# A change to a kernel

A Trainium2 kernel in Tile for eight cores. Each change is traced through the code before it is run; then its result is given, and at the end why.

## The inputs

From the reference program:

~~~python
kernel_name = 'mk_adaln_ffn_d1_seqx_r4_5d9366'
~~~

The reference program's inputs, by name, type and shape, before any split over the cores:

~~~text
x: bfloat16 [8, 256, 256]
cond_256: bfloat16 [8, 64]
L0_cond_q_right: bfloat16 [4, 64]
L0_cond_spectral_gate: bfloat16 [1, 1, 1, 64]
L0_ffn_router_w: bfloat16 [256, 8]
L0_ffn_router_b: bfloat16 [8]
L0_ffn_w1: bfloat16 [8, 256, 2048]
L0_ffn_b1: bfloat16 [8, 2048]
L0_ffn_w2: bfloat16 [8, 1024, 256]
L0_ffn_b2: bfloat16 [8, 256]
~~~

## The kernel

This version passes the check below.

~~~python
import ml_dtypes
import numpy as np
import concourse.bass as bass
import concourse.tile as tile
from concourse import mybir
BF = mybir.dt.bfloat16
F16 = mybir.dt.float16
F32 = mybir.dt.float32
I32 = mybir.dt.int32
ALU = mybir.AluOpType
ACTF = mybir.ActivationFunctionType
AX = mybir.AxisListType
CAPS = (32, 64)
SERVED = 32
GROUPS = [list(range(8))]
CORES = ("core_a", "core_b", "hbm")
def input_shard_spec():
    return {
        "x": (CORES, None, None),
    }
def _quaternion_table():
    left = [[(0, 1), (1, -1), (2, -1), (3, -1)],
            [(1, 1), (0, 1), (3, -1), (2, 1)],
            [(2, 1), (3, 1), (0, 1), (1, -1)],
            [(3, 1), (2, -1), (1, 1), (0, 1)]]
    right = [[(0, 1), (1, -1), (2, -1), (3, -1)],
             [(1, 1), (0, 1), (3, 1), (2, -1)],
             [(2, 1), (3, -1), (0, 1), (1, 1)],
             [(3, 1), (2, 1), (1, -1), (0, 1)]]
    conj = [1, -1, -1, -1]
    t = np.zeros((13, 2, 37), np.float32)
    for jj in range(2):
        for i in range(4):
            for a in range(4):
                q, s = left[i][a]
                t[q, jj, i * 4 + a] = s
        for jt in range(2):
            for a in range(4):
                q, s = right[a][2 * jt + jj]
                t[8 + q, jj, 16 + jt * 4 + a] = s * conj[q]
        t[12, jj, 24] = 1
        for r in range(8):
            t[r, jj, 25 + r] = 1
        for r in range(4):
            t[8 + r, jj, 33 + r] = 1
    return t.reshape(13, 74).astype(ml_dtypes.bfloat16)
def _serve_overflow(tc, ins, sb, ps, xr, oh, pos, over, rev, ones, ident, res):
    nc = tc.nc
    w1, b1, w2, b2 = (ins["L0_ffn_" + n] for n in ("w1", "b1", "w2", "b2"))
    w1v = w1.rearrange("e (k p) f -> p e k f", p=128)
    n_ = SERVED
    loose = dict(channel_multiplier=0, allow_small_or_imprecise_dtypes=True)
    lim = sb.tile([128, 2, 8], F32, name="o_lim")
    for t in range(2):
        nc.gpsimd.iota(lim[:, t, :], [[256, 8]], base=CAPS[t], **loose)
    slot = sb.tile([128, n_], F32, name="o_slot")
    nc.gpsimd.iota(slot[:], [[1, n_]], base=0, **loose)
    steps = sb.tile([1, 8, 8], F32, name="o_steps")
    nc.gpsimd.iota(steps[:], [[0, 8], [n_, 8]], base=0, **loose)
    base = sb.tile([1, 8], F32, name="o_base")
    nc.gpsimd.iota(base[:], [[256, 8]], base=CAPS[0], **loose)
    for t in range(2):
        nc.vector.scalar_tensor_tensor(lim[:, t, :], lim[:, t, :], pos[:, t:t + 1], oh[:, t, :],
                                       op0=ALU.is_le, op1=ALU.mult)
    beyond = sb.tile([128, 2], F32, name="o_beyond")
    nc.vector.reduce_max(beyond[:], lim[:], axis=AX.X)
    posx = sb.tile([128, 2], F32, name="o_posx")
    nc.vector.scalar_tensor_tensor(posx[:], pos[:], 1.0, beyond[:], op0=ALU.add, op1=ALU.mult)
    nc.vector.tensor_scalar_add(posx[:], posx[:], -1.0)
    ov = sb.tile([1, 8], F32, name="o_ov")
    nc.vector.tensor_tensor(ov[:], over[:, 0, :], over[:, 1, :], op=ALU.max)
    rem = sb.tile([1, 8], F32, name="o_rem")
    nc.vector.tensor_scalar_add(rem[:], over[:, 1, :], float(CAPS[1] - CAPS[0]))
    nc.vector.scalar_tensor_tensor(rem[:], ov[:], 0.0, rem[:], op0=ALU.is_gt, op1=ALU.mult)
    nc.vector.tensor_tensor(steps[:], rem[:].unsqueeze(2).to_broadcast([1, 8, 8]), steps[:], op=ALU.is_gt)
    n_steps = sb.tile([1, 1], F32, name="o_n")
    nc.vector.reduce_sum(n_steps[:], steps[:].rearrange("p e i -> p (e i)"), axis=AX.X)
    n_int = sb.tile([1, 1], I32, name="o_ni")
    nc.vector.tensor_copy(n_int[:], n_steps[:])
    top = sb.tile([1, 1], F32, name="o_top")
    hit = sb.tile([1, 8], F32, name="o_hit")
    mine = sb.tile([1, 8], F32, name="o_mine")
    eid = sb.tile([1, 1], I32, name="o_eid")
    off = sb.tile([1, 8], F32, name="o_off8")
    offb = sb.tile([1, 1], BF, name="o_offb")
    offs = sb.tile([128, 1], F32, name="o_off")
    posd = sb.tile([128, 2], F32, name="o_posd")
    go = sb.tile([128, 2, n_], BF, name="o_g")
    got = sb.tile([n_, 2, 128], BF, name="o_gt")
    xg = sb.tile([128, 2, n_], BF, name="o_xg")
    a1 = [sb.tile([128, 2, 512], BF, name=f"o_w1{i}") for i in range(4)]
    a2 = sb.tile([128, 8, 256], BF, name="o_w2")
    c1 = sb.tile([16, 128], BF, name="o_b1r")
    c2 = sb.tile([1, 256], BF, name="o_b2r")
    bias = sb.tile([128, 16], F32, name="o_b1")
    sig = sb.tile([128, 8, n_], BF, name="o_sg")
    h = sb.tile([128, 8, n_], BF, name="o_h")
    ysb = sb.tile([n_, 256], BF, name="o_y")
    count = nc.values_load(n_int[0:1, 0:1], min_val=0, max_val=64)
    with tc.For_i(0, count) as _:
        nc.vector.reduce_max(top[:], rem[:], axis=AX.X)
        nc.vector.scalar_tensor_tensor(hit[:], rem[:], top[:], rev[0:1, 0, :], op0=ALU.is_ge, op1=ALU.mult)
        nc.vector.reduce_max(top[:], hit[:], axis=AX.X)
        nc.vector.tensor_scalar(eid[:], top[:], -1.0, 8.0, op0=ALU.mult, op1=ALU.add)
        nc.vector.tensor_scalar(mine[:], rev[0:1, 0, :], top[:], None, op0=ALU.is_equal)
        nc.vector.tensor_tensor(off[:], mine[:], base[:], op=ALU.mult)
        nc.vector.reduce_max(offb[:], off[:], axis=AX.X)
        nc.vector.scalar_tensor_tensor(rem[:], mine[:], float(-n_), rem[:], op0=ALU.mult, op1=ALU.add)
        nc.vector.scalar_tensor_tensor(base[:], mine[:], float(n_), base[:], op0=ALU.mult, op1=ALU.add)
        e = nc.values_load(eid[0:1, 0:1], engines=[mybir.EngineType.SP], min_val=0, max_val=7)
        for q in range(2):
            for i in (1, 0):
                f0 = i * 1024 + q * 512
                nc.sync.dma_start(a1[2 * q + i][:], w1v[:, bass.ds(e, 1), :, f0:f0 + 512])
            if q == 0:
                nc.sync.dma_start(c1[:], b1[bass.ds(e, 1), :].rearrange("o (j p) -> (o j) p", p=128))
                nc.sync.dma_start(c2[:], b2[bass.ds(e, 1), :])
        nc.sync.dma_start(a2[:], w2[bass.ds(e, 1), :, :].rearrange("o (j p) d -> p (o j) d", p=128))
        op_ = ps.tile([128, 1], F32, tag="b", name="o_op")
        nc.tensor.matmul(op_[:], ones[0:1, 0:128], offb[:], start=True, stop=True)
        nc.vector.tensor_copy(offs[:], op_[:])
        nc.vector.tensor_scalar(posd[:], posx[:], offs[:], None, op0=ALU.subtract)
        for t in range(2):
            nc.vector.tensor_scalar(go[:, t, :], slot[:], posd[:, t:t + 1], None, op0=ALU.is_equal)
        xp = ps.tile([128, 2, n_], F32, tag="b", name="o_xp")
        for d in range(2):
            for t in range(2):
                nc.tensor.matmul(xp[:, d, :], xr[:, t, d * 128:(d + 1) * 128], go[:, t, :],
                                 start=(d == 0 and t == 0), stop=(d == 1 and t == 1))
        nc.vector.tensor_copy(xg[:], xp[:])
        gp = ps.tile([n_, 2, 128], BF, tag="b", name="o_gp")
        for t in range(2):
            nc.tensor.transpose(gp[:, t, :], go[:, t, :], ident[:])
        nc.scalar.copy(got[:], gp[:])
        bp = ps.tile([128, 16], F32, tag="b", name="o_bp")
        nc.tensor.matmul(bp[:], c1[:], ident[0:16, 0:16], start=True, stop=True)
        nc.vector.tensor_copy(bias[:], bp[:])
        for q in range(2):
            hp = ps.tile([128, 4, 2, n_], F32, tag="b", name="o_hp")
            for j in range(4):
                for i in (1, 0):
                    for d in range(2):
                        nc.tensor.matmul(hp[:, j, i, :], a1[2 * q + i][:, d, j * 128:(j + 1) * 128],
                                         xg[:, d, :], start=(j == 0 and i == 1 and d == 0),
                                         stop=(j == 3 and i == 0 and d == 1))
            for j in range(4):
                k = 4 * q + j
                nc.scalar.activation(sig[:, k, :], hp[:, j, 1, :], ACTF.Sigmoid, bias=bias[:, 8 + k:9 + k])
            for j in range(4):
                k = 4 * q + j
                nc.vector.scalar_tensor_tensor(h[:, k, :], hp[:, j, 0, :], bias[:, k:k + 1], sig[:, k, :],
                                               op0=ALU.add, op1=ALU.mult)
        yp = ps.tile([n_, 256], F32, tag="b", name="o_yp")
        nc.tensor.matmul(yp[:], ones[0:1, 0:n_], c2[:], start=True, stop=False)
        for j in range(8):
            nc.tensor.matmul(yp[:], h[:, j, :], a2[:, j, :], start=False, stop=(j == 7))
        nc.scalar.copy(ysb[:], yp[:])
        rp = ps.tile([128, 2, 256], F32, tag="b", name="o_rp")
        for t in range(2):
            nc.tensor.matmul(rp[:, t, :], got[:, t, :], ysb[:], start=(t == 0), stop=(t == 1))
        nc.vector.tensor_tensor(res[:], rp[:], res[:], op=ALU.add)
def kernel(tc, ins, outs):
    nc = tc.nc
    ins = {k: v[tuple(slice(None) for _ in v.shape)] for k, v in ins.items()}
    x, out = ins["x"], outs[0][:, :, :]
    cond, qr, spectral = ins["cond_256"], ins["L0_cond_q_right"], ins["L0_cond_spectral_gate"]
    rw, rb = ins["L0_ffn_router_w"], ins["L0_ffn_router_b"]
    w1, b1, w2, b2 = (ins["L0_ffn_" + n] for n in ("w1", "b1", "w2", "b2"))
    pid = nc.sync.partition_id()
    table = nc.inline_tensor(_quaternion_table(), name="quat_table")
    with (
        tc.sbuf_pool(name="sb", bufs=1) as sb,
        tc.sbuf_pool(name="hp", bufs=6) as hp,
        tc.psum_pool(name="ps", bufs=4) as ps,
        tc.psum_pool(name="psy", bufs=1) as psy,
        tc.manual_schedule(),
    ):
        gs = sb.tile([13, 64], BF, name="gs")
        nc.gpsimd.dma_start(gs[12:13, :], spectral.rearrange("a b c d -> (a b c) d"))
        rwt = sb.tile([64, 4, 8], BF, name="rwt")
        rwv = rw.rearrange("(i c) e -> c i e", c=64)
        nc.gpsimd.dma_start(rwt[:], rwv)
        st = sb.tile([13, 2, 37], BF, name="st")
        nc.scalar.dma_start(st[:], table[:, :].rearrange("r (j c) -> r j c", j=2))
        nc.sync.dma_start(gs[0:8, :], cond[:, :])
        nc.sync.dma_start(gs[8:12, :], qr[:, :])
        xn = sb.tile([128, 2, 256], BF, name="xn")
        nc.scalar.dma_start(xn[:], x[0].rearrange("(p two) d -> p two d", two=2))
        rbt = sb.tile([1, 8], BF, name="rbt")
        nc.scalar.dma_start(rbt[:], rb.unsqueeze(0))
        nc.scalar.preload_act_table(ACTF.Sigmoid)
        w1t = sb.tile([128, 2, 2048], BF, name="w1t")
        w1v = w1.rearrange("e (k p) f -> p e k f", p=128)
        for k in range(2):
            nc.sync.dma_start(w1t[:, k, :], w1v[:, bass.ds(pid, 1), k, :])
        b1r = sb.tile([16, 128], BF, name="b1r")
        nc.sync.dma_start(b1r[:], b1[bass.ds(pid, 1), :].rearrange("o (j p) -> (o j) p", p=128))
        b2r = sb.tile([1, 256], BF, name="b2r")
        nc.sync.dma_start(b2r[:], b2[bass.ds(pid, 1), :])
        w2t = sb.tile([128, 8, 256], BF, name="w2t")
        nc.sync.dma_start(w2t[:], w2[bass.ds(pid, 1), :, :].rearrange("o (j p) d -> p (o j) d", p=128))
        ident = sb.tile([128, 128], BF, name="ident")
        nc.gpsimd.memset(ident[:], 1.0)
        nc.gpsimd.affine_select(
            out=ident[:], in_=ident[:], compare_op=ALU.is_equal, fill=0.0, base=0,
            pattern=[[1, 128]], channel_multiplier=-1,
        )
        tri = sb.tile([128, 128], BF, name="tri")
        nc.gpsimd.memset(tri[:], 1.0)
        nc.gpsimd.affine_select(
            out=tri[:], in_=tri[:], compare_op=ALU.is_gt, fill=0.0, base=0,
            pattern=[[1, 128]], channel_multiplier=-1,
        )
        rev = sb.tile([128, 2, 8], F32, name="rev")
        nc.gpsimd.iota(rev[:], [[0, 2], [-1, 8]], base=8, channel_multiplier=0,
                       allow_small_or_imprecise_dtypes=True)
        erow = sb.tile([1, 2, 8], BF, name="erow")
        nc.gpsimd.iota(erow[:], [[0, 2], [256, 8]], base=0, channel_multiplier=0,
                       allow_small_or_imprecise_dtypes=True)
        wtab = sb.tile([128, 512], F16, name="wtab")
        nc.gpsimd.iota(wtab[:], [[16, 4], [256, 8], [1, 16]], base=0, channel_multiplier=0,
                       allow_small_or_imprecise_dtypes=True)
        res = sb.tile([128, 2, 256], F32, name="res")
        ones = sb.tile([128, 512], BF, name="ones")
        nc.vector.memset(ones[:], 1.0)
        caps = sb.tile([1, 2, 8], F32, name="caps")
        nc.vector.memset(caps[:, 0, :], float(CAPS[0]))
        nc.vector.memset(caps[:, 1, :], float(CAPS[1]))
        half = sb.tile([128, 2], F32, name="half")
        nc.vector.memset(half[:], -0.5)
        bits = sb.tile([128, 2, 8], F32, name="bits")
        for e in range(8):
            nc.vector.memset(bits[:, :, e:e + 1], float(2 ** (7 - e)))
        i2 = sb.tile([128, 64], BF, name="i2")
        nc.vector.tensor_add(i2[:], ident[:, 0:64], ident[:, 64:128])
        yb = [psy.tile([128, 512], F32, name=f"yb{i}") for i in range(4)]
        def keep_warm(n, cols=512):
            for _ in range(n):
                nc.tensor.matmul(yb[3][:, 0:cols], ones[:, 0:128], ones[:, 0:cols], start=True, stop=True)
        keep_warm(4)
        keep_warm(1, 256)
        qp = ps.tile([128, 37], F32, tag="b", name="qp")
        nc.tensor.matmul(qp[0:64, :], gs[:], st[:, 0, :], start=True, stop=True)
        nc.tensor.matmul(qp[64:128, :], gs[:], st[:, 1, :], start=True, stop=True)
        keep_warm(1)
        rwp = ps.tile([128, 4, 8], F32, tag="b", name="rwp")
        for p in (0, 64):
            nc.tensor.matmul(rwp[p:p + 64], ident[0:64, 0:64], rwt[:], start=True, stop=True)
        keep_warm(1, 256)
        xt = sb.tile([128, 2, 2, 128], BF, name="xt")
        xtp = ps.tile([128, 2, 2, 128], BF, tag="b", name="xtp")
        for t in range(2):
            for d in range(2):
                nc.tensor.transpose(xtp[:, t, d, :], xn[:, t, d * 128:(d + 1) * 128], ident[:])
        q = sb.tile([128, 37], F32, name="q")
        nc.vector.tensor_copy(q[:], qp[:])
        sq = sb.tile([128, 12], F32, name="sq")
        nrm = sb.tile([128, 2], F32, name="nrm")
        for i, (a, b) in enumerate(((25, 33), (33, 37))):
            nc.vector.tensor_tensor_reduce(sq[:, a - 25:b - 25], q[:, a:b], q[:, a:b], 1.0, 1e-8,
                                           ALU.mult, ALU.add, nrm[:, i:i + 1])
        rs = sb.tile([128, 2], F32, name="rs")
        nc.gpsimd.tensor_tensor(rs[:], nrm[:], half[:], op=ALU.pow)
        pm = sb.tile([128, 2, 4, 4], F32, name="pm")
        nc.vector.tensor_tensor(
            pm[:],
            q[:, 0:16].rearrange("p (i a) -> p i a", i=4).unsqueeze(1).to_broadcast([128, 2, 4, 4]),
            q[:, 16:24].rearrange("p (t a) -> p t a", t=2).unsqueeze(2).to_broadcast([128, 2, 4, 4]),
            op=ALU.mult,
        )
        rwg = sb.tile([128, 4, 8], F32, name="rwg")
        nc.vector.tensor_scalar(rwg[:], rwp[:], q[:, 24:25], None, op0=ALU.mult)
        m = sb.tile([128, 2, 4], F32, name="m")
        nc.vector.reduce_sum(m[:], pm[:], axis=AX.X)
        rot = sb.tile([128, 8, 64], BF, name="rot")
        mf = m[:].rearrange("p t i -> p (t i)")
        nc.gpsimd.tensor_tensor(
            rot[:], mf.unsqueeze(2).to_broadcast([128, 8, 64]),
            i2[:].unsqueeze(1).to_broadcast([128, 8, 64]), op=ALU.mult)
        for t in range(2):
            nc.scalar.copy(xt[:, t], xtp[:, t])
        wp = sb.tile([128, 2, 8, 4], F32, name="wp")
        nc.vector.tensor_tensor(
            wp[:],
            rwg[:].rearrange("p i e -> p e i").unsqueeze(1).to_broadcast([128, 2, 8, 4]),
            m[:].unsqueeze(2).to_broadcast([128, 2, 8, 4]),
            op=ALU.mult,
        )
        wr = sb.tile([128, 2, 8], F32, name="wr")
        nc.vector.reduce_sum(wr[:], wp[:], axis=AX.X)
        scg = sb.tile([128, 2], F32, name="scg")
        nc.vector.tensor_scalar(scg[:, 1:2], rs[:, 0:1], rs[:, 1:2], q[:, 24:25], op0=ALU.mult, op1=ALU.mult)
        wrh = sb.tile([128, 2, 2, 8], BF, name="wrh")
        nc.vector.tensor_scalar(wrh[:, 0], wr[:], rs[:, 0:1], rs[:, 1:2], op0=ALU.mult, op1=ALU.mult)
        nc.vector.tensor_tensor(scg[:, 0:1], rs[:, 0:1], rs[:, 1:2], op=ALU.mult)
        xts = sb.tile([128, 2, 2, 128], BF, name="xts")
        for t in range(2):
            nc.scalar.activation(xts[:, t], xtp[:, t], ACTF.Copy, scale=scg[:, 1:2])
        nc.vector.scalar_tensor_tensor(wrh[:, 1], wr[:], scg[:, 0:1], wrh[:, 0], op0=ALU.mult,
                                       op1=ALU.subtract)
        rotv = rot[:].rearrange("p (t i) c -> p t (i c)", t=2)
        lg = ps.tile([128, 2, 8], F32, tag="b", name="lg")
        nc.tensor.matmul(lg[:, 0, :], ones[0:1, 0:128], rbt[:], start=True, stop=False)
        nc.tensor.matmul(lg[:, 1, :], ones[0:1, 0:128], rbt[:], start=False, stop=False)
        keep_warm(1, 384)
        for h in range(2):
            for t in range(2):
                for d in range(2):
                    nc.tensor.matmul(lg[:, t, :], xt[:, t, d, :], wrh[:, h, d, :],
                                     start=False, stop=(t == 1 and d == 1 and h == 1))
        rk = ps.tile([128, 2, 8], F32, tag="b", name="rk")
        nc.tensor.matmul(rk[:].rearrange("p t e -> p (t e)"), ones[0:1, 0:128],
                         erow[:].rearrange("p t e -> p (t e)"), start=True, stop=False)
        xr = sb.tile([128, 2, 256], BF, name="xr")
        for t in range(2):
            xrp = ps.tile([128, 256], F32, tag="b", name="xrp")
            for d in range(2):
                nc.tensor.matmul(xrp[:], xts[:, t, d, :], rotv[:, d, :], start=(d == 0), stop=(d == 1))
            nc.scalar.copy(xr[:, t, :], xrp[:])
        keep_warm(1)
        mx = sb.tile([128, 2], F32, name="mx")
        nc.vector.reduce_max(mx[:], lg[:], axis=AX.X)
        hit = sb.tile([128, 2, 8], F32, name="hit")
        hits = sb.tile([128, 2], F32, name="hits")
        for t in range(2):
            nc.vector.scalar_tensor_tensor(hit[:, t, :], lg[:, t, :], mx[:, t:t + 1], bits[:, t, :],
                                           op0=ALU.is_ge, op1=ALU.mult, accum_out=hits[:, t:t + 1])
        oh = sb.tile([128, 2, 8], BF, name="oh")
        nc.vector.scalar_tensor_tensor(oh[:], hit[:], 2.0, hits[:].unsqueeze(2).to_broadcast([128, 2, 8]),
                                       op0=ALU.mult, op1=ALU.is_gt)
        nc.tensor.matmul(rk[:].rearrange("p t e -> p (t e)"), tri[:],
                         oh[:].rearrange("p t e -> p (t e)"), start=False, stop=False)
        nc.tensor.matmul(rk[:, 1, :], ones[:, 0:128], oh[:, 0, :], start=False, stop=True)
        cnt = ps.tile([128, 2, 8], F32, tag="b", name="cnt")
        for c, t in ((0, 0), (1, 0), (1, 1)):
            nc.tensor.matmul(cnt[:, c, :], ones[:, 0:128], oh[:, t, :], start=(c == 0), stop=(t == 1))
        keep_warm(2)
        sel = sb.tile([128, 2, 8], F32, name="sel")
        pos = sb.tile([128, 2], F32, name="pos")
        for t in range(2):
            nc.vector.tensor_tensor_reduce(sel[:, t, :], rk[:, t, :], oh[:, t, :], 1.0, 0.0,
                                           ALU.mult, ALU.add, pos[:, t:t + 1])
        g = sb.tile([128, 2, 512], BF, name="g")
        for t, c0, c1 in ((0, 0, 256), (1, 0, 256), (1, 256, 512)):
            nc.vector.tensor_scalar(g[:, t, c0:c1], wtab[:, c0:c1], pos[:, t:t + 1], None,
                                    op0=ALU.is_equal)
        over = sb.tile([1, 2, 8], F32, name="over")
        nc.vector.tensor_tensor(over[:], cnt[0:1], caps[:], op=ALU.subtract)
        flag = sb.tile([1, 1], I32, name="flag")
        nc.vector.reduce_max(flag[:], over[:].rearrange("p t e -> p (t e)"), axis=AX.X)
        nc.gpsimd.tensor_copy(res[:], xn[:])
        xs = [sb.tile([128, 8, w], BF, name=f"xs{w}") for w in (64, 66)]
        xin = [sb.tile([128, 8, w], BF, name=f"xin{w}") for w in (64, 66)]
        nc.scalar.copy(xs[1][:, :, 64:66], cnt[:, 1, :].unsqueeze(2).to_broadcast([128, 8, 2]))
        yi = [sb.tile([128, 2, 256], BF, name=f"yi{i}") for i in range(2)]
        ys = [sb.tile([128, 2, 256], BF, name=f"ys{i}") for i in range(2)]
        ob = [sb.tile([128, 256], BF, name=f"ob{t}") for t in range(2)]
        every = [sb.tile([128, 8, 256], BF, name=f"every{t}") for t in range(2)]
        with tc.collective(
            replica_groups=GROUPS,
            shared_outs=[a[:] for a in (*xin, *yi, *every)], sems=9,
        ) as cc:
            def dispatch(ph):
                inc = cc.remote_dma_broadcast_einops(
                    xin[ph][:], xs[ph][:], remote_sem=cc.sems[ph], rearrange="R p S f -> S p R f")
                cc.wait_inc(cc.sems[ph], inc, acquire=[xin[ph][:]])
            xgp = [ps.tile([128, 256], F32, tag="b", name="xgp") for d in range(2)]
            for t in range(2):
                for d in range(2):
                    nc.tensor.matmul(xgp[d][:], xr[:, t, d * 128:(d + 1) * 128], g[:, t, 0:256],
                                     start=(t == 0), stop=(t == 1))
            for d in range(2):
                nc.tensor.matmul(yb[d][:, 0:256], xr[:, 1, d * 128:(d + 1) * 128], g[:, 1, 256:512],
                                 start=True, stop=True)
            for ph in range(2):
                for d in range(2):
                    dst = xs[ph][:, :, d * 32:(d + 1) * 32].rearrange("p e (n r) -> p n e r", n=2)
                    src = (yb if ph else xgp)[d][:, 0:256].rearrange("p (n e r) -> p n e r", n=2, e=8)
                    if d == 1:
                        nc.scalar.copy(dst, src)
                    else:
                        nc.vector.tensor_copy(dst, src)
                dispatch(ph)
            overflow = nc.values_load(flag[0:1, 0:1], min_val=-64, max_val=256)
            with tc.If(overflow > 0):
                _serve_overflow(tc, ins, sb, ps, xr, oh, pos, over, rev, ones, ident, res)
            b1p = ps.tile([128, 16], F32, tag="b", name="b1p")
            nc.tensor.matmul(b1p[:], b1r[:], ident[0:16, 0:16], start=True, stop=True)
            b1c = sb.tile([128, 16], F32, name="b1c")
            nc.vector.tensor_copy(b1c[:], b1p[:])
            gt = sb.tile([128, 4, 2, 128], BF, name="gt")
            def transpose_g(t):
                gtp = ps.tile([128, 4, 128], BF, tag="b", name="gtp")
                for n in range(2 + 2 * t):
                    nc.tensor.transpose(gtp[:, n, :], g[:, t, n * 128:(n + 1) * 128], ident[:])
                nc.scalar.copy(gt[:, 0:2 + 2 * t, t, :], gtp[:, 0:2 + 2 * t, :])
            def init_y(ph):
                for n in range(2):
                    nc.tensor.matmul(yb[2 * ph + n][:, 0:256], ones[0:1, 0:128], b2r[:],
                                     start=True, stop=False)
            init_y(0)
            transpose_g(0)
            transpose_g(1)
            hb = [ps.tile([128, 2, 32, 8], F32, tag="b", name=f"hb{i}") for i in range(4)]
            hs = {}
            wide = sb.tile([1, 2], F32, name="wide")
            width = sb.tile([1, 1], I32, name="width")
            shapes = [nc.tensor.shape_register(i) for i in range(2)]
            def measure():
                nc.vector.reduce_max(wide[:, 0:1], xin[1][0:1, :, 64], axis=AX.X)
                nc.vector.tensor_scalar(wide[:, 1:2], wide[:, 0:1], -32.0, 1.0, op0=ALU.add, op1=ALU.max)
                nc.vector.tensor_scalar(width[:], wide[:, 1:2], 32.0, None, op0=ALU.min)
            def set_width():
                w = nc.values_load(width[0:1, 0:1], engines=[mybir.EngineType.PE], min_val=1, max_val=32)
                nc.tensor.move_shape(shapes, [[(1, w), (66, 8)], [(8, w), (1, 8)]])
            def ffn1(ph, j):
                hp_ = hb[j % 4]
                for i, ag in enumerate((1, 0)):
                    for d in range(2):
                        w = w1t[:, d, ag * 1024 + j * 128: ag * 1024 + (j + 1) * 128]
                        src, dst = xin[ph][:, :, d * 32:(d + 1) * 32].rearrange("p k r -> p r k"), hp_[:, i]
                        if ph == 1:
                            src, dst = src.shape_from_register(shapes[0]), dst.shape_from_register(shapes[1])
                        nc.tensor.matmul(dst, w, src, start=(i == 0 and d == 0), stop=(i == 1 and d == 1))
            def gate(ph, j):
                sig = hp.tile([128, 32, 8], BF, tag="sg", name="sg")
                nc.scalar.activation(sig[:], hb[j % 4][:, 0], ACTF.Sigmoid, bias=b1c[:, 8 + j:9 + j])
                return sig
            def apply(ph, j, sig):
                h = hp.tile([128, 32, 8], BF, tag="h", name="h")
                nc.vector.scalar_tensor_tensor(h[:], hb[j % 4][:, 1], b1c[:, j:j + 1], sig[:],
                                               op0=ALU.add, op1=ALU.mult)
                hs[ph, j] = h
            def glu(ph, j):
                apply(ph, j, gate(ph, j))
            def ffn2(ph, j):
                h = hs.pop((ph, j))
                for n in range(2):
                    nc.tensor.matmul(yb[2 * ph + n][:, 0:256], h[:, n * 16:(n + 1) * 16, :], w2t[:, j, :],
                                     start=False, stop=(j == 7))
            def give_back(ph):
                nc.vector.tensor_copy(ys[ph][:, 0, :], yb[2 * ph][:, 0:256])
                nc.scalar.copy(ys[ph][:, 1, :], yb[2 * ph + 1][:, 0:256])
                inc = cc.remote_dma_broadcast_einops(
                    yi[ph][:], ys[ph][:], remote_sem=cc.sems[2 + ph],
                    rearrange="R (r S) n d -> S (R r) n d")
                cc.wait_inc(cc.sems[2 + ph], inc, acquire=[yi[ph][:]])
            ov = out.rearrange("b (p t) d -> t p b d", t=2)
            ops = []
            def combine(t, n0, n1):
                if n0 == 0:
                    ops.append(yb[t][:, 256:512])
                for n in range(n0, n1):
                    nc.tensor.matmul(ops[t], gt[:, n, t, :], yi[n // 2][:, n % 2, :],
                                     start=(n == 0), stop=(n == 1 + 2 * t))
            sent = {}
            def finish(t, pieces):
                nc.vector.tensor_tensor(ob[t][:], ops[t], res[:, t, :], op=ALU.add)
                for k in range(pieces):
                    part = slice(k * 128 // pieces, (k + 1) * 128 // pieces)
                    sem = cc.sems[4 + t + k]
                    inc = cc.remote_dma_broadcast_einops(
                        every[t][part], ob[t][part], remote_sem=sem, repeat="R p f -> S p R f")
                    sent.setdefault(t, []).append((sem, inc, part))
            def store(t, p0, p1, queue):
                queue.dma_start(ov[t][p0:p1], every[t][p0:p1])
            def arrive(t, queues=()):
                for i, (sem, inc, part) in enumerate(sent[t]):
                    cc.wait_inc(sem, inc, acquire=[every[t][part]])
                    if queues:
                        store(t, part.start, part.stop, queues[i])
            for j in range(8):
                ffn1(0, j)
                glu(0, j)
                if j == 2:
                    init_y(1)
                    measure()
                if j == 6:
                    set_width()
                if j >= 2:
                    ffn2(0, j - 2)
            ffn1(1, 0)
            glu(1, 0)
            ffn2(0, 6)
            ffn1(1, 1)
            sig = gate(1, 1)
            ffn2(0, 7)
            give_back(0)
            apply(1, 1, sig)
            ffn1(1, 2)
            glu(1, 2)
            ffn2(1, 0)
            ffn1(1, 3)
            glu(1, 3)
            ffn2(1, 1)
            ffn1(1, 4)
            glu(1, 4)
            ffn2(1, 2)
            combine(0, 0, 2)
            finish(0, 1)
            ffn1(1, 5)
            glu(1, 5)
            ffn1(1, 6)
            glu(1, 6)
            ffn1(1, 7)
            glu(1, 7)
            for j in range(3, 7):
                ffn2(1, j)
            combine(1, 0, 2)
            ffn2(1, 7)
            give_back(1)
            arrive(0)
            store(0, 0, 64, nc.scalar)
            for _ in range(10):
                nc.tensor.matmul(hb[0][:, 0].rearrange("p r k -> p (r k)"), ones[:, 0:128], ones[:, 0:256],
                                 start=True, stop=True)
            combine(1, 2, 4)
            finish(1, 4)
            store(0, 64, 128, nc.gpsimd)
            arrive(1, (nc.sync, nc.scalar, nc.sync, nc.scalar))
~~~

## The check

Each version is built for the chip and then run in the instruction-level simulator with its race detector on. The run must end, and the outputs must be finite and agree with the reference within bounds. A version can fail by a data race, a semaphore race, a deadlock, NaN or inf, wrong values, a read of memory that it has not written, or a refusal by the build. The simulator fills memory that was never written with NaN and refuses most reads of bytes that still belong to an earlier tile. Tile gives a tile its slot at its first write; tiles of one tag take their slots in the order in which the code first writes them, while other ready work may be reordered; a deadlock over slots is found when the kernel is built.

## Change 1, to the kernel above

~~~diff
--- before.py
+++ after.py
@@ -44,7 +44,7 @@
         for r in range(4):
             t[8 + r, jj, 33 + r] = 1
     return t.reshape(13, 74).astype(ml_dtypes.bfloat16)
-def _serve_overflow(tc, ins, sb, ps, xr, oh, pos, over, rev, ones, ident, res):
+def _serve_overflow(tc, ins, sb, banks, xr, oh, pos, over, rev, ones, ident, res):
     nc = tc.nc
     w1, b1, w2, b2 = (ins["L0_ffn_" + n] for n in ("w1", "b1", "w2", "b2"))
     w1v = w1.rearrange("e (k p) f -> p e k f", p=128)
@@ -116,27 +116,27 @@
                 nc.sync.dma_start(c1[:], b1[bass.ds(e, 1), :].rearrange("o (j p) -> (o j) p", p=128))
                 nc.sync.dma_start(c2[:], b2[bass.ds(e, 1), :])
         nc.sync.dma_start(a2[:], w2[bass.ds(e, 1), :, :].rearrange("o (j p) d -> p (o j) d", p=128))
-        op_ = ps.tile([128, 1], F32, tag="b", name="o_op")
-        nc.tensor.matmul(op_[:], ones[0:1, 0:128], offb[:], start=True, stop=True)
-        nc.vector.tensor_copy(offs[:], op_[:])
+        op_ = banks[0][:, 0:1]
+        nc.tensor.matmul(op_, ones[0:1, 0:128], offb[:], start=True, stop=True)
+        nc.vector.tensor_copy(offs[:], op_)
         nc.vector.tensor_scalar(posd[:], posx[:], offs[:], None, op0=ALU.subtract)
         for t in range(2):
             nc.vector.tensor_scalar(go[:, t, :], slot[:], posd[:, t:t + 1], None, op0=ALU.is_equal)
-        xp = ps.tile([128, 2, n_], F32, tag="b", name="o_xp")
+        xp = banks[1][:, 0:2 * n_].rearrange("p (d n) -> p d n", d=2)
         for d in range(2):
             for t in range(2):
                 nc.tensor.matmul(xp[:, d, :], xr[:, t, d * 128:(d + 1) * 128], go[:, t, :],
                                  start=(d == 0 and t == 0), stop=(d == 1 and t == 1))
-        nc.vector.tensor_copy(xg[:], xp[:])
-        gp = ps.tile([n_, 2, 128], BF, tag="b", name="o_gp")
-        for t in range(2):
-            nc.tensor.transpose(gp[:, t, :], go[:, t, :], ident[:])
-        nc.scalar.copy(got[:], gp[:])
-        bp = ps.tile([128, 16], F32, tag="b", name="o_bp")
-        nc.tensor.matmul(bp[:], c1[:], ident[0:16, 0:16], start=True, stop=True)
-        nc.vector.tensor_copy(bias[:], bp[:])
+        nc.vector.tensor_copy(xg[:], xp)
+        gp = banks[0][0:n_, 0:256].rearrange("p (t c) -> p t c", t=2)
+        for t in range(2):
+            nc.tensor.matmul(gp[:, t, :], go[:, t, :], ident[:], start=(t == 0), stop=(t == 1))
+        nc.scalar.copy(got[:], gp)
+        bp = banks[1][:, 0:16]
+        nc.tensor.matmul(bp, c1[:], ident[0:16, 0:16], start=True, stop=True)
+        nc.vector.tensor_copy(bias[:], bp)
         for q in range(2):
-            hp = ps.tile([128, 4, 2, n_], F32, tag="b", name="o_hp")
+            hp = banks[q][:, 0:8 * n_].rearrange("p (j i n) -> p j i n", j=4, i=2)
             for j in range(4):
                 for i in (1, 0):
                     for d in range(2):
@@ -150,15 +150,15 @@
                 k = 4 * q + j
                 nc.vector.scalar_tensor_tensor(h[:, k, :], hp[:, j, 0, :], bias[:, k:k + 1], sig[:, k, :],
                                                op0=ALU.add, op1=ALU.mult)
-        yp = ps.tile([n_, 256], F32, tag="b", name="o_yp")
-        nc.tensor.matmul(yp[:], ones[0:1, 0:n_], c2[:], start=True, stop=False)
+        yp = banks[0][0:n_, 0:256]
+        nc.tensor.matmul(yp, ones[0:1, 0:n_], c2[:], start=True, stop=False)
         for j in range(8):
-            nc.tensor.matmul(yp[:], h[:, j, :], a2[:, j, :], start=False, stop=(j == 7))
-        nc.scalar.copy(ysb[:], yp[:])
-        rp = ps.tile([128, 2, 256], F32, tag="b", name="o_rp")
+            nc.tensor.matmul(yp, h[:, j, :], a2[:, j, :], start=False, stop=(j == 7))
+        nc.scalar.copy(ysb[:], yp)
+        rp = banks[1][:].rearrange("p (t d) -> p t d", t=2)
         for t in range(2):
             nc.tensor.matmul(rp[:, t, :], got[:, t, :], ysb[:], start=(t == 0), stop=(t == 1))
-        nc.vector.tensor_tensor(res[:], rp[:], res[:], op=ALU.add)
+        nc.vector.tensor_tensor(res[:], rp, res[:], op=ALU.add)
 def kernel(tc, ins, outs):
     nc = tc.nc
     ins = {k: v[tuple(slice(None) for _ in v.shape)] for k, v in ins.items()}
@@ -170,7 +170,7 @@
     table = nc.inline_tensor(_quaternion_table(), name="quat_table")
     with (
         tc.sbuf_pool(name="sb", bufs=1) as sb,
-        tc.sbuf_pool(name="hp", bufs=6) as hp,
+        tc.sbuf_pool(name="hp", bufs=7) as hp,
         tc.psum_pool(name="ps", bufs=4) as ps,
         tc.psum_pool(name="psy", bufs=1) as psy,
         tc.manual_schedule(),
@@ -242,11 +242,10 @@
         qp = ps.tile([128, 37], F32, tag="b", name="qp")
         nc.tensor.matmul(qp[0:64, :], gs[:], st[:, 0, :], start=True, stop=True)
         nc.tensor.matmul(qp[64:128, :], gs[:], st[:, 1, :], start=True, stop=True)
-        keep_warm(1)
+        keep_warm(1, 320)
         rwp = ps.tile([128, 4, 8], F32, tag="b", name="rwp")
         for p in (0, 64):
             nc.tensor.matmul(rwp[p:p + 64], ident[0:64, 0:64], rwt[:], start=True, stop=True)
-        keep_warm(1, 256)
         xt = sb.tile([128, 2, 2, 128], BF, name="xt")
         xtp = ps.tile([128, 2, 2, 128], BF, tag="b", name="xtp")
         for t in range(2):
@@ -286,13 +285,13 @@
             m[:].unsqueeze(2).to_broadcast([128, 2, 8, 4]),
             op=ALU.mult,
         )
+        scg = sb.tile([128, 2], F32, name="scg")
+        nc.vector.tensor_tensor(scg[:, 0:1], rs[:, 0:1], rs[:, 1:2], op=ALU.mult)
         wr = sb.tile([128, 2, 8], F32, name="wr")
         nc.vector.reduce_sum(wr[:], wp[:], axis=AX.X)
-        scg = sb.tile([128, 2], F32, name="scg")
-        nc.vector.tensor_scalar(scg[:, 1:2], rs[:, 0:1], rs[:, 1:2], q[:, 24:25], op0=ALU.mult, op1=ALU.mult)
+        nc.vector.tensor_tensor(scg[:, 1:2], scg[:, 0:1], q[:, 24:25], op=ALU.mult)
         wrh = sb.tile([128, 2, 2, 8], BF, name="wrh")
-        nc.vector.tensor_scalar(wrh[:, 0], wr[:], rs[:, 0:1], rs[:, 1:2], op0=ALU.mult, op1=ALU.mult)
-        nc.vector.tensor_tensor(scg[:, 0:1], rs[:, 0:1], rs[:, 1:2], op=ALU.mult)
+        nc.vector.tensor_scalar(wrh[:, 0], wr[:], scg[:, 0:1], None, op0=ALU.mult)
         xts = sb.tile([128, 2, 2, 128], BF, name="xts")
         for t in range(2):
             nc.scalar.activation(xts[:, t], xtp[:, t], ACTF.Copy, scale=scg[:, 1:2])
@@ -302,7 +301,7 @@
         lg = ps.tile([128, 2, 8], F32, tag="b", name="lg")
         nc.tensor.matmul(lg[:, 0, :], ones[0:1, 0:128], rbt[:], start=True, stop=False)
         nc.tensor.matmul(lg[:, 1, :], ones[0:1, 0:128], rbt[:], start=False, stop=False)
-        keep_warm(1, 384)
+        keep_warm(1)
         for h in range(2):
             for t in range(2):
                 for d in range(2):
@@ -381,26 +380,26 @@
                     else:
                         nc.vector.tensor_copy(dst, src)
                 dispatch(ph)
-            overflow = nc.values_load(flag[0:1, 0:1], min_val=-64, max_val=256)
-            with tc.If(overflow > 0):
-                _serve_overflow(tc, ins, sb, ps, xr, oh, pos, over, rev, ones, ident, res)
             b1p = ps.tile([128, 16], F32, tag="b", name="b1p")
             nc.tensor.matmul(b1p[:], b1r[:], ident[0:16, 0:16], start=True, stop=True)
-            b1c = sb.tile([128, 16], F32, name="b1c")
-            nc.vector.tensor_copy(b1c[:], b1p[:])
-            gt = sb.tile([128, 4, 2, 128], BF, name="gt")
-            def transpose_g(t):
-                gtp = ps.tile([128, 4, 128], BF, tag="b", name="gtp")
+            gtp = ps.tile([128, 6, 128], BF, tag="b", name="gtp")
+            for t in range(2):
                 for n in range(2 + 2 * t):
-                    nc.tensor.transpose(gtp[:, n, :], g[:, t, n * 128:(n + 1) * 128], ident[:])
-                nc.scalar.copy(gt[:, 0:2 + 2 * t, t, :], gtp[:, 0:2 + 2 * t, :])
+                    nc.tensor.transpose(gtp[:, 2 * t + n, :], g[:, t, n * 128:(n + 1) * 128], ident[:])
             def init_y(ph):
                 for n in range(2):
                     nc.tensor.matmul(yb[2 * ph + n][:, 0:256], ones[0:1, 0:128], b2r[:],
                                      start=True, stop=False)
+            init_y(1)
+            banks = [ps.tile([128, 512], F32, tag="b", name="bank") for _ in range(2)]
+            overflow = nc.values_load(flag[0:1, 0:1], min_val=-64, max_val=256)
+            with tc.If(overflow > 0):
+                _serve_overflow(tc, ins, sb, banks, xr, oh, pos, over, rev, ones, ident, res)
             init_y(0)
-            transpose_g(0)
-            transpose_g(1)
+            b1c = sb.tile([128, 16], F32, name="b1c")
+            nc.vector.tensor_copy(b1c[:], b1p[:])
+            gt = sb.tile([128, 6, 128], BF, name="gt")
+            nc.scalar.copy(gt[:], gtp[:])
             hb = [ps.tile([128, 2, 32, 8], F32, tag="b", name=f"hb{i}") for i in range(4)]
             hs = {}
             wide = sb.tile([1, 2], F32, name="wide")
@@ -451,7 +450,7 @@
                 if n0 == 0:
                     ops.append(yb[t][:, 256:512])
                 for n in range(n0, n1):
-                    nc.tensor.matmul(ops[t], gt[:, n, t, :], yi[n // 2][:, n % 2, :],
+                    nc.tensor.matmul(ops[t], gt[:, 2 * t + n, :], yi[n // 2][:, n % 2, :],
                                      start=(n == 0), stop=(n == 1 + 2 * t))
             sent = {}
             def finish(t, pieces):
@@ -462,18 +461,14 @@
                     inc = cc.remote_dma_broadcast_einops(
                         every[t][part], ob[t][part], remote_sem=sem, repeat="R p f -> S p R f")
                     sent.setdefault(t, []).append((sem, inc, part))
-            def store(t, p0, p1, queue):
-                queue.dma_start(ov[t][p0:p1], every[t][p0:p1])
-            def arrive(t, queues=()):
-                for i, (sem, inc, part) in enumerate(sent[t]):
+            def arrive(t, queues):
+                for (sem, inc, part), queue in zip(sent[t], queues):
                     cc.wait_inc(sem, inc, acquire=[every[t][part]])
-                    if queues:
-                        store(t, part.start, part.stop, queues[i])
+                    queue.dma_start(ov[t][part], every[t][part])
             for j in range(8):
                 ffn1(0, j)
                 glu(0, j)
                 if j == 2:
-                    init_y(1)
                     measure()
                 if j == 6:
                     set_width()
@@ -489,32 +484,29 @@
             apply(1, 1, sig)
             ffn1(1, 2)
             glu(1, 2)
-            ffn2(1, 0)
             ffn1(1, 3)
             glu(1, 3)
-            ffn2(1, 1)
+            ffn2(1, 0)
             ffn1(1, 4)
             glu(1, 4)
-            ffn2(1, 2)
+            ffn2(1, 1)
+            ffn1(1, 5)
             combine(0, 0, 2)
             finish(0, 1)
-            ffn1(1, 5)
             glu(1, 5)
             ffn1(1, 6)
             glu(1, 6)
             ffn1(1, 7)
             glu(1, 7)
-            for j in range(3, 7):
+            for j in range(2, 7):
                 ffn2(1, j)
             combine(1, 0, 2)
             ffn2(1, 7)
             give_back(1)
-            arrive(0)
-            store(0, 0, 64, nc.scalar)
+            arrive(0, (nc.sync,))
             for _ in range(10):
                 nc.tensor.matmul(hb[0][:, 0].rearrange("p r k -> p (r k)"), ones[:, 0:128], ones[:, 0:256],
                                  start=True, stop=True)
             combine(1, 2, 4)
             finish(1, 4)
-            store(0, 64, 128, nc.gpsimd)
             arrive(1, (nc.sync, nc.scalar, nc.sync, nc.scalar))
~~~

### Trace

1. Hunks in order.
- `_serve_overflow`: the parameter `ps` becomes `banks`. Seven "b" tiles become views of two [128, 512] F32 tiles, and the two transposes become F32 matmuls.
- Pool `hp`: 6 to 7 buffers for tags `sg` and `h`.
- `keep_warm`: widths and counts change, all on `yb[3]`.
- `scg`: column 0 is computed first; column 1 and `wrh[:, 0]` derive from it.
- Before the `If`: `b1p`, one `gtp` [128, 6, 128], `init_y(1)` and `banks`. After it: `init_y(0)`, `b1c` and `gt` [128, 6, 128].
- `combine`: index `2 * t + n`. `store` is folded into `arrive`.
- Tail order: `ffn2(1, ·)` is moved, `combine(0)` follows `ffn1(1, 5)`, and the out-half for t=0 is stored once on `nc.sync`.

2. Names inside `_serve_overflow`. The old body used `ps` for `op_`, `xp`, `gp`, `bp`, `hp`, `yp` and `rp`. All seven are replaced, so no undefined `ps` remains. Views: `2 * n_` = 64 columns for `xp`; 256 for `gp` on 32 partitions; 16 for `bp`; `8 * n_` = 256 = 4·2·32 for `hp`; 256 for `yp`; 512 = 2·256 for `rp`. Each fits one 2 KiB bank.

3. Is `gp` right as a matmul? `nc.tensor.matmul(gp[:, t, :], go[:, t, :], ident[:], start=(t == 0), stop=(t == 1))` computes `go.T @ ident`, with shape [32, 128] in F32. The values are 0 or 1, so the BF copy into `got` is exact. With t=0 the written-bits of the bank's quadrant 0 are cleared. With t=1 columns 128:256 have clear bits, so it overwrites although `start` is false; that is the `first_mm` rule on the Trainium skill's "PSUM — Partial Sum Buffer" page. Correct.

4. Does sharing two banks leave stale sums or clobber live data? One trip on bank 0:
- `op_` starts a group, and is read into `offs`.
- `gp` starts, and is read into `got`.
- `hp` for q=0 starts at j=0, i=1, d=0. It is read by the sigmoids and by the `h` writes.
- `yp` starts with the bias row on partitions 0:32, adds eight products, and is read into `ysb`.

Bank 1: `xp`, `bp`, `hp` for q=1, `rp`. Each group's first matmul has `start` and covers the quadrants that the group uses. No two groups are open in one bank at once: `xp` is closed before `bp`, and `hp` q=1 closes before `rp`. The next user of each bank writes the same tile, so Tile orders it behind the reader. ScalarE and VectorE reads of `hp` fall in one tile, whose same-bank accesses Tile serializes. Second and last trips begin again with `op_` having `start=True`. Nothing stale survives.

5. Do the slots of tag "b" run out? There are four. Before the `If` the live order ends with `rk`, `cnt`, `xgp`, `xgp`. Then:
- `b1p` takes the first freed: `rk` ends with the `pos` reductions, which `g` needs anyway.
- `gtp` follows `cnt`, whose last readers are `over` and `nc.scalar.copy(xs[1][:, :, 64:66], ...)`, both earlier in the code.
- The two `bank` tiles follow the `xgp` tiles, whose readers are the `ph = 0` copies, also earlier.

So four are live: `b1p`, `gtp`, `bank`, `bank`. Inside the `If` no other "b" tile is asked for. That count is exact and would break if a third were needed; the old body's seven tiles were removed, which closes it.

6. Can `hb` then deadlock? `hb[0]` to `hb[3]` need all four slots. `b1p` is released by `nc.vector.tensor_copy(b1c[:], b1p[:])` and `gtp` by `nc.scalar.copy(gt[:], gtp[:])`, both after the `If` and before `ffn1(0, 0)`. Neither depends on PE work after `hb`. The banks' last accesses are inside the `If`. No cycle.

7. The banks are declared outside the `If` but first written inside its `For_i`. Does that place a slot wait wrongly? The slot comes at the first write. The earlier owners, the `xgp` tiles, are read before the `If`. In the old version the "b" tiles were also first written in the loop, and `top`, declared outside the loop, is first written inside it. How a release is emitted for a tile declared outside an `If` is not printed; it remains the uncertain point, with no printed line turning it into a fault.

8. `init_y(1)` before the `If`. It writes `yb[2]` and `yb[3]` columns 0:256 with `start=True`. Is anything later clearing those bits or overwriting? All `keep_warm` calls on `yb[3]` come earlier on PE, and matmuls complete in program order. `combine` uses `ops` in `yb[0]` and `yb[1]`. The overflow body touches only `banks`. The closing warm matmuls use `hb[0]`. So the bias stays until `ffn2(1, 0)`. `b2r` is filled by its DMA, which Tile orders. `init_y(0)` stays after the `yb[0]`, `yb[1]` copies of phase 1.

9. `gtp`: 6·128·2 = 1536 bytes, one bank. Transposes for t=0 fill indices 0, 1; t=1, n=0..3 fill 2..5. Unit-step even runs that start on a 4-byte boundary, as these do, keep each element at its address. `g[:, 0, 0:256]` and `g[:, 1, 0:512]` are written earlier. All six blocks are written before the full copy. `combine` reads `gt[:, 2 * t + n, :]`: t=0 gives 0, 1; t=1 gives 2..5. The indices agree.

10. `scg`. `nc.vector.tensor_tensor(scg[:, 0:1], ...)` comes before its uses in `scg[:, 1:2]` and `wrh[:, 0]`. `rs` comes from GpSimd and `q` from VectorE, both earlier. `wr * (rs0*rs1)` differs from `(wr*rs0)*rs1` by FP32 rounding, and `wrh[:, 1]` still holds the remainder of the same product `wr * scg[:, 0:1]`. Selection could move only on near-ties.

11. Tail order. `ffn2(1, j)` runs for 0, 1, then 2..6, then 7: each once, the last with `stop`. Live `h` tiles at `apply(1, 7)`: j = 2..7, six, within seven buffers. Growth is 512 bytes per tag, negligible. `ffn1(1, 5)` rewrites `hb[1]` after `apply(1, 1)`; `ffn1(1, 6)` rewrites `hb[2]` after `glu(1, 2)`. `finish(0, 1)` on VectorE precedes `apply(1, 5)`; it needs `combine(0, 0, 2)`, which needs `yi[0]` from every core's earlier `give_back(0)`. That send does not depend on phase-1 glu 5, so no cross-core cycle forms.

12. Semaphores and stores. Indices remain `4 + t + k`: 4 for t=0, 5..8 for t=1, of 9. `arrive(0, (nc.sync,))` zips one entry, waits on `sems[4]` acquiring `every[0][0:128]`, then stores all 128 rows, which replaces both removed halves. `arrive(1, ...)` has four parts and four queues. Every row is stored once, after its wait. The sync store for t=0 waits only on sends made before it on every core.

13. Weighing. Groups, slots, indices and waits all close. The riskiest new access is the reuse of `banks` in the conditional loop under an exactly full tag; the per-group `start=True` and the absence of any other "b" tile in the `If` close it. The unprinted release handling of step 7 and the rounding of step 10 leave a small remainder. The forecast is a pass.

Verdict before the run: it passes the check (chance of passing: 83 in 100).

### Result

The version passed the check.

## Why change 1 passed

A near version deadlocked:

~~~text
concourse.bass_interp.DeadlockException: Deadlock detected!
Tile o_op_427 (needed by I-326, BassTileConditionalBlock from kernel.py::395) is waiting for a slot of tag 'b' of pool 'ps' (bufs=4); only 2 of that tag's slots are held (by b1p_301, gtp_303), but this control-flow block can't start until as many are free as its body uses.
If the tiles on a line above must be live at the same time, raise bufs= for their tag or give some of them another tag.
Core 0, ins I-511, InstMatmult from kernel.py::391 deadlocked waiting for instruction I-326, BassTileConditionalBlock from kernel.py::395 to start in instruction I-511
[cut]
~~~

From that version to this one:

~~~diff
--- before.py
+++ after.py
@@ -45,5 +45,5 @@
             t[8 + r, jj, 33 + r] = 1
     return t.reshape(13, 74).astype(ml_dtypes.bfloat16)
-def _serve_overflow(tc, ins, sb, ps, xr, oh, pos, over, rev, ones, ident, res):
+def _serve_overflow(tc, ins, sb, banks, xr, oh, pos, over, rev, ones, ident, res):
     nc = tc.nc
     w1, b1, w2, b2 = (ins["L0_ffn_" + n] for n in ("w1", "b1", "w2", "b2"))
@@ -117,25 +117,25 @@
                 nc.sync.dma_start(c2[:], b2[bass.ds(e, 1), :])
         nc.sync.dma_start(a2[:], w2[bass.ds(e, 1), :, :].rearrange("o (j p) d -> p (o j) d", p=128))
-        op_ = ps.tile([128, 1], F32, tag="b", name="o_op")
-        nc.tensor.matmul(op_[:], ones[0:1, 0:128], offb[:], start=True, stop=True)
-        nc.vector.tensor_copy(offs[:], op_[:])
+        op_ = banks[0][:, 0:1]
+        nc.tensor.matmul(op_, ones[0:1, 0:128], offb[:], start=True, stop=True)
+        nc.vector.tensor_copy(offs[:], op_)
         nc.vector.tensor_scalar(posd[:], posx[:], offs[:], None, op0=ALU.subtract)
         for t in range(2):
             nc.vector.tensor_scalar(go[:, t, :], slot[:], posd[:, t:t + 1], None, op0=ALU.is_equal)
-        xp = ps.tile([128, 2, n_], F32, tag="b", name="o_xp")
+        xp = banks[1][:, 0:2 * n_].rearrange("p (d n) -> p d n", d=2)
         for d in range(2):
             for t in range(2):
                 nc.tensor.matmul(xp[:, d, :], xr[:, t, d * 128:(d + 1) * 128], go[:, t, :],
                                  start=(d == 0 and t == 0), stop=(d == 1 and t == 1))
-        nc.vector.tensor_copy(xg[:], xp[:])
-        gp = ps.tile([n_, 2, 128], BF, tag="b", name="o_gp")
-        for t in range(2):
-            nc.tensor.transpose(gp[:, t, :], go[:, t, :], ident[:])
-        nc.scalar.copy(got[:], gp[:])
-        bp = ps.tile([128, 16], F32, tag="b", name="o_bp")
-        nc.tensor.matmul(bp[:], c1[:], ident[0:16, 0:16], start=True, stop=True)
-        nc.vector.tensor_copy(bias[:], bp[:])
+        nc.vector.tensor_copy(xg[:], xp)
+        gp = banks[0][0:n_, 0:256].rearrange("p (t c) -> p t c", t=2)
+        for t in range(2):
+            nc.tensor.matmul(gp[:, t, :], go[:, t, :], ident[:], start=(t == 0), stop=(t == 1))
+        nc.scalar.copy(got[:], gp)
+        bp = banks[1][:, 0:16]
+        nc.tensor.matmul(bp, c1[:], ident[0:16, 0:16], start=True, stop=True)
+        nc.vector.tensor_copy(bias[:], bp)
         for q in range(2):
-            hp = ps.tile([128, 4, 2, n_], F32, tag="b", name="o_hp")
+            hp = banks[q][:, 0:8 * n_].rearrange("p (j i n) -> p j i n", j=4, i=2)
             for j in range(4):
                 for i in (1, 0):
@@ -151,13 +151,13 @@
                 nc.vector.scalar_tensor_tensor(h[:, k, :], hp[:, j, 0, :], bias[:, k:k + 1], sig[:, k, :],
                                                op0=ALU.add, op1=ALU.mult)
-        yp = ps.tile([n_, 256], F32, tag="b", name="o_yp")
-        nc.tensor.matmul(yp[:], ones[0:1, 0:n_], c2[:], start=True, stop=False)
+        yp = banks[0][0:n_, 0:256]
+        nc.tensor.matmul(yp, ones[0:1, 0:n_], c2[:], start=True, stop=False)
         for j in range(8):
-            nc.tensor.matmul(yp[:], h[:, j, :], a2[:, j, :], start=False, stop=(j == 7))
-        nc.scalar.copy(ysb[:], yp[:])
-        rp = ps.tile([128, 2, 256], F32, tag="b", name="o_rp")
+            nc.tensor.matmul(yp, h[:, j, :], a2[:, j, :], start=False, stop=(j == 7))
+        nc.scalar.copy(ysb[:], yp)
+        rp = banks[1][:].rearrange("p (t d) -> p t d", t=2)
         for t in range(2):
             nc.tensor.matmul(rp[:, t, :], got[:, t, :], ysb[:], start=(t == 0), stop=(t == 1))
-        nc.vector.tensor_tensor(res[:], rp[:], res[:], op=ALU.add)
+        nc.vector.tensor_tensor(res[:], rp, res[:], op=ALU.add)
 def kernel(tc, ins, outs):
     nc = tc.nc
@@ -392,7 +392,8 @@
                                      start=True, stop=False)
             init_y(1)
+            banks = [ps.tile([128, 512], F32, tag="b", name="bank") for _ in range(2)]
             overflow = nc.values_load(flag[0:1, 0:1], min_val=-64, max_val=256)
             with tc.If(overflow > 0):
-                _serve_overflow(tc, ins, sb, ps, xr, oh, pos, over, rev, ones, ident, res)
+                _serve_overflow(tc, ins, sb, banks, xr, oh, pos, over, rev, ones, ident, res)
             init_y(0)
             b1c = sb.tile([128, 16], F32, name="b1c")
~~~

The tightest place is PSUM tag 'b', whose pool has `bufs=4`, across the `If`. `b1p` and `gtp` are written before the block, and only `nc.vector.tensor_copy(b1c[:], b1p[:])` and `nc.scalar.copy(gt[:], gtp[:])`, both after it, let them go. Two slots are left for the block.

The deciding rule comes from the message: a control-flow block cannot start until as many slots are free as its body uses. The near version has the same two holders, and its body still calls `ps.tile` at seven places (`o_hp` twice a trip). Tile stopped at `o_op_427` with "only 2 of that tag's slots are held (by b1p_301, gtp_303)". The block waits for slots whose releases stand behind it. The waiting matmul I-511 is likely from `init_y(0)`.

Here `banks = [ps.tile([128, 512], F32, tag="b", name="bank") for _ in range(2)]` makes the need exactly two, and the body asks the pool for nothing. In the original kernel the `If` stood before `b1p`, so neither tile was held across it.

Reusing the two banks is sound: each group opens with `start` true after the previous reader. A matmul into F32 replaces the BF transpose, so `gp` fits the shared tile.

On a chip. No chip run of this version is shown, and a pass in the simulator leaves that open.

The trace in hindsight. Step 5 decided it: four live tiles, and no further "b" tile inside the `If`. Step 6 supplied the other half, that both releases follow the `If`. The trace had the count but not the rule that the whole block waits for its body's slots, which the message shows.

Step 5 has one false count, which step 1 shares ("Seven "b" tiles"): "the old body's seven tiles" were seven `ps.tile` calls but eight tiles a trip, since `o_hp` is made for each of two `q`. The conclusion stands.

The pass settles for the checker step 7's doubt about tiles declared outside the block and first written inside, which rested on unprinted release handling. It also settles that step 10's rounding stays within bounds for the inputs run. The other counts hold on recount: 1536 bytes, six live `h` tiles, semaphores 4 and 5 to 8 of nine.

To carry over. When tiles that its body does not use are made to live across a conditional block, count the slots of their tag that remain free and compare them with what the block's body takes, because, as the message puts it, the block can't start until as many are free as its body uses. If the releases stand after the block and the written order is fixed, as by `tc.manual_schedule()` here, the body must fit in the remainder, as two pre-made banks do.
